# Two routed expert layers around linear attention, with residuals kept on chip

A Trainium2 kernel in raw Bass, and a series of changes to it. Each change is traced through the code, then its result is given.

The kernel takes 8192 tokens as 16 tiles of 512 and keeps the residual `x` in SBUF through an expert layer, an attention layer and a second expert layer. In an expert layer each tile is normalised, transposed and run through the shared expert, while the router scatters its rows to DRAM regions; 39 slots then load rows for the routed experts, run them and scatter the results, which `add_picks` adds back. The fp32 products of the expert layers are built from high and low `F32R` parts, made by the Scalar engine (`xT_high`, `h_high`) and the Vector engine (`xT_low`, `h_low`). Each engine walks the same tiles and slots through `over` or `over_tiles`, partly as literal iterations and partly in `Fori` pairs, and buffers alternate by `par`. Counting semaphores, whose values are computed from the tile or slot index, order every hand-over between engines and DMAs.

## The inputs

The reference program's inputs, by name, type and shape:

~~~text
L0_attn_x: float32 [32, 256, 128]
L0_attn_Wq: float32 [128, 128]
L0_attn_bq: float32 [128]
L0_attn_Wk: float32 [128, 128]
L0_attn_Wv: float32 [128, 128]
L0_attn_bv: float32 [128]
L0_attn_Wo: float32 [128, 128]
L0_attn_bo: float32 [128]
L0_ffn_shared_gate: float32 [256, 128]
L0_ffn_shared_up: float32 [256, 128]
L0_ffn_shared_down: float32 [128, 256]
L0_ffn_gate_w: float32 [8, 128, 256]
L0_ffn_up_w: float32 [8, 128, 256]
L0_ffn_down_w: float32 [8, 256, 128]
L0_ffn_router_w: float32 [8, 128]
L0_ffn_routing_bias: float32 [8]
~~~

## The kernel

This version passes the check below. Parts that the changes do not touch are left out, as marked.

~~~python
from contextlib import ExitStack
import concourse.bass as bass
from concourse import mybir
F32 = mybir.dt.float32
F32R = mybir.dt.float32r
BF16 = mybir.dt.bfloat16
I32 = mybir.dt.int32
ALU = mybir.AluOpType
ACT = mybir.ActivationFunctionType
AX_X = mybir.AxisListType.X
P = 128
SUB = 4
TT = P * SUB
EXPERTS = 9
ROUTED = EXPERTS - 1
PICKS = 2
INNER = 256
HALVES = INNER // P
WIDE = 2 * INNER + HALVES * P
HEADS = 16
HEAD = P // HEADS
EPS = 1e-5
SCALE = float(HEAD) ** -0.25
ROW = P + 1
ROUTE_STEPS = 24
MASK_STEP, PSUM_READ_STEP = 12, 20
LOGITS = slice(0, SUB * ROUTED)
RANKS = slice(64, 64 + (SUB + 1) * ROUTED)
class Ix:
    def __init__(self, t, par=None, half=None):
        self.t = t
        self.par = t % 2 if par is None else par
        self.half = t // 2 if half is None else half
    splits = False
    def at(self, d):
        return Ix(self.t + d, (self.par + d) % 2, self.half + (self.par + d) // 2)
    def is_(self, *values):
        return isinstance(self.t, int) and self.t in values
def wait_count(eng, sem, value):
    if isinstance(value, int) and value <= 0:
        return
    eng.wait_ge(sem, value)
def pairs(eng, lo, hi, body):
    with eng.Fori(lo, hi) as p:
        body(Ix(p * 2 + 1, 1, p))
        body(Ix(p * 2 + 2, 0, p + 1))
def over_tiles(eng, tiles, f, body):
    if f:
        return over(eng, tiles, body)
    def splitting(i):
        i.splits = True
        body(i)
    body(Ix(0))
    splitting(Ix(1))
    splitting(Ix(2))
    pairs(eng, 1, ROUTED // 2, splitting)
    pairs(eng, ROUTED // 2, (tiles - 3) // 2, body)
    for t in range(tiles - 3, tiles):
        body(Ix(t))
def over(eng, count, body):
    last_pair = (count - 3) // 2
    for t in range(3):
        body(Ix(t))
    pairs(eng, 1, last_pair, body)
    for t in range(2 * last_pair + 1, count):
        body(Ix(t))
def macaron(nc, x_in, w_experts, router_wT, routing_bias, w_attn, bq, bv, bo, out):
    tokens = x_in.shape[0]
    tiles = tokens // TT
    slots = PICKS * tiles + ROUTED - 1
    region = tokens + TT
    nobody = PICKS * tokens
    FFN1, ATTN, FFN2 = 0, tiles, 2 * tiles
    per_ffn = tiles + slots
    M_ATTN = per_ffn
    SLOTS_OF = (slots - slots // 2, slots // 2)
    TILES_OF = tiles // 2
    x_view = x_in.rearrange("(n b p j) d -> n p b (j d)", b=2, p=P, j=2)
    out_view = out.rearrange("(n b p j) d -> n p b (j d)", b=2, p=P, j=2)
    x_rows = nc.dram_tensor("x_rows", (ROUTED * region + TT, ROW), F32, kind="Internal").ap()
    y_rows = nc.dram_tensor("y_rows", (nobody + 2 * TT, P), F32, kind="Internal").ap()
    y_view = y_rows[0:nobody].rearrange("(n b p j w) d -> n p b (j w d)", b=2, p=P, j=2, w=PICKS)
    with ExitStack() as ctx:
        def sb(name, shape, dt=F32):
            return ctx.enter_context(nc.sbuf_tensor(name, shape, dt))
        def bank(name):
            return ctx.enter_context(nc.psum_tensor(name, [P, 512], F32))
        def sem(name):
            return ctx.enter_context(nc.semaphore(name))
        def two(name, shape, dt=F32):
            return [sb(f"{name}{i}", shape, dt) for i in range(2)]
        x = sb("x", [P, tiles, TT])
        w_raw = two("w_raw", [P, WIDE])
        w_gu = sb("w_gu", [P, EXPERTS, 2, 2 * INNER], F32R)
        w_dn = sb("w_dn", [P, EXPERTS, 2, HALVES * P], F32R)
        slot_gu = two("slot_gu", [P, 2, 2 * INNER], F32R)
        slot_dn = two("slot_dn", [P, 2, HALVES * P], F32R)
        attn_raw = sb("attn_raw", [P, 4 * P])
        attn_hi = sb("attn_hi", [P, 3 * P], F32R)
# ... lines 100 to 105 left out
        bq_col = sb("bq_col", [P, 1])
        bq_scaled = sb("bq_scaled", [P, 1])
        bv_b = sb("bv_b", [P, P])
        bo_b = sb("bo_b", [P, P])
        ident = sb("ident", [P, P])
        before = sb("before", [P, P], BF16)
        all_ones = sb("all_ones", [P, P], BF16)
        earlier = sb("earlier", [P, SUB, ROUTED, ROUTED])
        head_mask = sb("head_mask", [P, P])
        neg_half = sb("neg_half", [P, SUB])
        eps = sb("eps", [P, SUB])
        ones = sb("ones", [P, TT])
        widths = (tiles * PICKS * SUB, ROUTED, slots + 1, tiles, PICKS, SUB)
        starts = [sum(widths[:i]) for i in range(len(widths))]
        counting_i = sb("counting_i", [P, sum(widths)], I32)
        counting = sb("counting", [P, sum(widths)])
        def part(a, i):
            return a[:, starts[i]:starts[i] + widths[i]]
        def result_numbers(t):
            return part(counting, 0).rearrange("p (t n) -> p t n", t=tiles)[:, bass.ds(t, 1), :].rearrange(
                "p a (w s) -> p (a w) s", w=PICKS)
        region_start, slot_number, tile_rows, pick_number, nobody_numbers = [part(counting, i) for i in range(1, 6)]
        stats = sb("stats", [P, SUB, 6])
        mv = two("mv", [P, SUB, 2])
        var_eps = two("var_eps", [P, SUB])
        rstd = two("rstd", [P, SUB])
        xn = two("xn", [P, SUB, P])
        xT_hi = two("xT_hi", [P, TT], F32R)
        xT_lo = two("xT_lo", [P, TT], F32R)
        send = two("send", [P, PICKS, SUB, ROW])
        send_to = two("send_to", [P, PICKS, SUB], I32)
        pad = sb("pad", [P, SUB, ROW])
        RW = SUB * ROUTED
        z = sb("z", [P, RW])
        z_square = sb("z_square", [P, RW])
        z_nudge = sb("z_nudge", [P, RW])
        z_safe = sb("z_safe", [P, RW])
        z_silu = sb("z_silu", [P, RW])
        z_recip = sb("z_recip", [P, RW])
        prob = sb("prob", [P, SUB, ROUTED])
        beaten = sb("beaten", [P, SUB, ROUTED, ROUTED])
        tied = sb("tied", [P, SUB, ROUTED, ROUTED])
        rank = sb("rank", [P, SUB, ROUTED])
        mask = sb("mask", [P, SUB + 1, ROUTED], BF16)
        pick = sb("pick", [P, PICKS, SUB, ROUTED])
        pick_prob = sb("pick_prob", [P, PICKS, SUB, ROUTED])
        score = sb("score", [P, PICKS, SUB])
        total = sb("total", [P, SUB])
        inv_total = sb("inv_total", [P, SUB])
# ... lines 155 to 159 left out
        SL = slots + 1
# ... lines 161 to 173 left out
        pad_table = sb("pad_table", [1, ROUTED], I32)
        silu_g = two("silu_g", [P, TT])
        h = two("h", [P, TT])
        h_hi = two("h_hi", [P, TT], F32R)
        h_lo = two("h_lo", [P, TT], F32R)
        yT = sb("yT", [P, TT])
        y_out = two("y_out", [P, SUB, P])
        number = two("number", [P, SUB])
        moved = sb("moved", [P, SUB])
        y_to = two("y_to", [P, SUB], I32)
        anchor = sb("anchor", [P, 1])
        y_in = two("y_in", [P, SUB, PICKS, P])
        q_silu = silu_g[0][:]
        k_silu = silu_g[1][:].rearrange("p (s d) -> p s d", s=SUB)
        phi_q = two("phi_q", [P, TT])
        phi_k = sb("phi_k", [P, SUB, P])
        v_sb = h[0][:].rearrange("p (s d) -> p s d", s=SUB)
# ... lines 191 to 205 left out
        stats_done, mv_done = sem("stats_done"), sem("mv_done")
        var_eps_done, rstd_done, xn_done = sem("var_eps_done"), sem("rstd_done"), sem("xn_done")
        xT_psum, xT_hi_done, xT_lo_done = sem("xT_psum"), sem("xT_hi_done"), sem("xT_lo_done")
        logits_psum, route_step, z_silu_done = sem("logits_psum"), sem("route_step"), sem("z_silu_done")
        ranks_psum, send_done, filled_reset = sem("ranks_psum"), sem("send_done"), sem("filled_reset")
# ... lines 211 to 228 left out
        SPLIT_ROUTER, SPLIT_ATTN = 1, EXPERTS + 2
        TABLE_STEPS = 16
        def split_expert(e):
            return e + 2
        def x_tile(t):
            return x[:, bass.ds(t, 1), :].rearrange("p a n -> p (a n)")
        def x_sub(t, j):
            return x[:, bass.ds(t, 1), j * P:(j + 1) * P].rearrange("p a n -> p (a n)")
        def n_tile(f, t):
            return f * per_ffn + t
        def n_slot(f, s):
            return f * per_ffn + tiles + s
        def m_tile(f, t):
            return f * (per_ffn + tiles) + t
        def m_slot(f, s):
            return f * (per_ffn + tiles) + tiles + s
        def sent_count(f, i, each=SUB * PICKS * 16):
            return (f * TILES_OF + i.half + 1) * each
        def slot_count(f, i, each=16):
            return (f * SLOTS_OF[i.par] + i.half + 1) * each
        block = ctx.enter_context(nc.Block())
        @block.sync
        def _(sp):
            sp.dma_start(x[:, 0, :].rearrange("p (b n) -> p b n", b=2), x_view[0]).then_inc(x_first, 16)
            sp.dma_start(router_raw[:], router_wT).then_inc(router_loaded, 16)
            sp.dma_start(bias_b[:], routing_bias.partition_broadcast(P)).then_inc(router_loaded, 16)
            sp.dma_start(w_raw[0][:], w_experts[0]).then_inc(w_loaded[0], 16)
            for t in range(1, 4):
                sp.dma_start(x[:, t, :].rearrange("p (b n) -> p b n", b=2), x_view[t]).then_inc(x_some, 16)
            with sp.Fori(4, tiles) as t:
                sp.dma_start(x[:, bass.ds(t, 1), :].rearrange("p a (b n) -> p (a b) n", b=2),
                             x_view[bass.ds(t, 1)].rearrange("a p b n -> p (a b) n")).then_inc(x_rest, 16)
            sp.dma_start(attn_raw[:], w_attn).then_inc(attn_loaded, 16)
            sp.dma_start(bq_col[:], bq).then_inc(attn_loaded, 16)
            sp.dma_start(bv_b[:], bv.partition_broadcast(P)).then_inc(attn_loaded, 16)
            sp.dma_start(bo_b[:], bo.partition_broadcast(P)).then_inc(attn_loaded, 16)
            sp.wait_ge(pad_ready, 1)
            sp.dma_start(x_rows[ROUTED * region:ROUTED * region + TT].rearrange("(p j) d -> p j d", j=SUB),
                         pad[:]).then_inc(nobody_region, 16)
            def load_expert(i):
                sp.wait_ge(split_lo, i.t)
                sp.dma_start(w_raw[i.par][:], w_experts[bass.ds(i.t, 1)].rearrange("e p n -> p (e n)")
                             ).then_inc(w_loaded[i.par], 16)
            pairs(sp, 0, ROUTED // 2, load_expert)
            def load_rows(f, i):
                row = sp.value_load(row_table[0:1, bass.ds(i.t, 1)], min_val=0, max_val=ROUTED * region)
                if not i.is_(0, 1):
                    sp.wait_ge(number_done, f * slots + i.t - 1)
                sp.dma_start(send[i.par][:, 0], x_rows[bass.ds(row, TT)].rearrange("(p j) d -> p j d", j=SUB)
                             ).then_inc(rows_loaded[i.par], 16)
            def load_gate_up(f, i):
                e = sp.value_load(w_table[0:1, bass.ds(i.t, 1)], min_val=1, max_val=ROUTED)
                if not i.is_(0, 1):
                    sp.wait_ge(gu_psum, 2 * n_slot(f, i.t - 2) + 2)
                sp.dma_start(slot_gu[i.par][:].bitcast(F32).rearrange("p a n -> p (a n)"),
                             w_gu[:, bass.ds(e, 1)].bitcast(F32).rearrange("p e a n -> p (e a n)")
                             ).then_inc(gu_loaded[i.par], 16)
            def load_down(f, i):
                e = sp.value_load(w_table[0:1, bass.ds(i.t, 1)], min_val=1, max_val=ROUTED)
                if not i.is_(0, 1):
                    sp.wait_ge(down_done, 2 * n_slot(f, i.t - 2) + 2)
                sp.dma_start(slot_dn[i.par][:].bitcast(F32).rearrange("p a n -> p (a n)"),
                             w_dn[:, bass.ds(e, 1)].bitcast(F32).rearrange("p e a n -> p (e a n)")
                             ).then_inc(dn_loaded[i.par], 16)
            def load_picks(f, i):
                if f or not i.is_(0, 1):
                    sp.wait_ge(picks_added, 2 * (f * tiles + i.t) - 2)
                sp.dma_start(y_in[i.par][:].rearrange("p (b j) w d -> p b (j w d)", b=2),
                             y_view[bass.ds(i.t, 1)].rearrange("a p b n -> p (a b) n")).then_inc(y_loaded[i.par], 16)
            def store_tile(i):
                sp.wait_ge(picks_added, 2 * (tiles + i.t) + 2)
                sp.dma_start(out_view[bass.ds(i.t, 1)].rearrange("a p b n -> p (a b) n"),
                             x[:, bass.ds(i.t, 1), :].rearrange("p a (b n) -> p (a b) n", b=2)).then_inc(stored, 16)
            for f in range(2):
                if f == 0:
                    sp.wait_ge(split_lo, split_expert(ROUTED))
                sp.wait_ge(table_step, (f + 1) * TABLE_STEPS)
                for i in (Ix(0), Ix(1)):
                    load_gate_up(f, i)
                    load_down(f, i)
# ... lines 309 to 313 left out
                sp.wait_ge(nobody_region, 16)
                sp.wait_ge(sent[0], sent_count(f, Ix(tiles - 2)))
                sp.wait_ge(sent[1], sent_count(f, Ix(tiles - 1)))
                load_rows(f, Ix(0))
                load_rows(f, Ix(1))
                def slot(i):
                    if not i.is_(slots - 2, slots - 1):
# ... lines 321 to 325 left out
                over(sp, slots, slot)
                sp.wait_ge(y_sent[0], slot_count(f, Ix(slots - 1), SUB * 16))
                sp.wait_ge(y_sent[1], slot_count(f, Ix(slots - 2), SUB * 16))
                load_picks(f, Ix(0))
                load_picks(f, Ix(1))
                def ahead(i):
                    if f:
                        store_tile(i)
                    if not i.is_(tiles - 2, tiles - 1):
                        load_picks(f, i.at(2))
                over(sp, tiles, ahead)
            sp.wait_ge(stored, 16 * tiles)
        @block.gpsimd
        def _(pool):
            pool.iota(part(counting_i, 0), [[PICKS * TT, tiles], [1, PICKS], [PICKS * TT // 2, 2], [PICKS, 2]], base=0,
                      channel_multiplier=2 * PICKS).then_inc(counted, 1)
            pool.iota(part(counting_i, 1), [[region, ROUTED]], base=0, channel_multiplier=0).then_inc(counted, 1)
            pool.iota(part(counting_i, 2), [[1, slots + 1]], base=0, channel_multiplier=0).then_inc(counted, 1)
            pool.iota(part(counting_i, 3), [[TT, tiles]], base=0, channel_multiplier=0).then_inc(counted, 1)
            pool.iota(part(counting_i, 4), [[1, PICKS]], base=0, channel_multiplier=0).then_inc(counted, 1)
            pool.iota(part(counting_i, 5), [[1, SUB]], base=nobody, channel_multiplier=SUB).then_inc(counted, 1)
            pool.memset(neg_half[:], -0.5).then_inc(memsets, 1)
            pool.memset(eps[:], EPS).then_inc(memsets, 1)
            pool.memset(ident[:], 0.0).then_inc(memsets, 1)
            pool.wait_ge(memsets, 3)
            pool.affine_select(out=ident[:], in_=ident[:], compare_op=ALU.not_equal, fill=1.0, base=0,
                               pattern=[[-1, P]], channel_multiplier=1).then_inc(consts_ready, 1)
            def norm_scale(step, par):
                pool.wait_ge(mv_done, step + 1)
                pool.tensor_tensor(var_eps[par][:], mv[par][:, :, 1], eps[:], ALU.add).then_inc(var_eps_done, 1)
                pool.wait_ge(var_eps_done, step + 1)
                pool.tensor_tensor(rstd[par][:], var_eps[par][:], neg_half[:], ALU.pow).then_inc(rstd_done, 1)
            norm_scale(0, 0)
            norm_scale(1, 1)
            pool.memset(head_mask[:], 1.0).then_inc(memsets, 1)
            pool.memset(ones[:], 1.0).then_inc(memsets, 1)
            pool.memset(before[:], 1.0).then_inc(memsets, 1)
            pool.memset(all_ones[:], 1.0).then_inc(memsets, 1)
            pool.memset(anchor[:], 0.0).then_inc(memsets, 1)
            pool.wait_ge(memsets, 8)
            pool.affine_select(out=before[:], in_=before[:], compare_op=ALU.is_ge, fill=0.0, base=-1,
                               pattern=[[1, P]], channel_multiplier=-1).then_inc(consts_ready, 1)
            blocks = head_mask[:].rearrange("p (h d) -> p h d", d=HEAD)
            pool.affine_select(out=blocks, in_=blocks, compare_op=ALU.is_ge, fill=0.0, base=0,
                               pattern=[[-HEAD, HEADS], [0, HEAD]], channel_multiplier=1).then_inc(memsets, 1)
            pool.wait_ge(memsets, 9)
            pool.affine_select(out=blocks, in_=blocks, compare_op=ALU.is_ge, fill=0.0, base=HEAD - 1,
                               pattern=[[HEAD, HEADS], [0, HEAD]], channel_multiplier=-1).then_inc(consts_ready, 1)
            def anchor_waits(count):
                wait_count(pool, anchored, count)
                pool.tensor_tensor(anchor[:], eps[:, 0:1], eps[:, 0:1], ALU.add).then_inc(anchored, 1)
            ANCHORS = 2 + slots
            def ffn_tile(f):
                def body(i):
                    r = f * tiles + i.t
                    pool.wait_ge(route_step, (r + 1) * ROUTE_STEPS)
                    pool.wait_ge(send_done, r + 1)
                    if i.is_(tiles - 2, tiles - 1):
                        anchor_waits(f * ANCHORS + i.t - (tiles - 2))
                    else:
                        norm_scale((FFN2 if f else FFN1) + i.t + 2, i.par)
                    for w in range(PICKS):
                        for j in range(SUB):
                            pool.indirect_dma_start(
                                x_rows, bass.IndirectOffsetOnAxis(ap=send_to[i.par][:, w, j:j + 1], axis=0),
                                send[i.par][:, w, j, :], None).then_inc(sent[i.par], 16)
                return body
            def slot_tile(f):
                def body(i):
                    pool.wait_ge(y_to_done, f * slots + i.t + 1)
                    pool.wait_ge(y_taken, n_slot(f, i.t) + 1)
                    anchor_waits(f * ANCHORS + 2 + i.t)
                    for j in range(SUB):
                        pool.indirect_dma_start(
                            y_rows, bass.IndirectOffsetOnAxis(ap=y_to[i.par][:, j:j + 1], axis=0),
                            y_out[i.par][:, j, :], None).then_inc(y_sent[i.par], 16)
                return body
            def attention_tile(i):
                norm_scale(ATTN + i.t + 2, i.par)
                pool.wait_ge(q_silu_done, i.t + 1)
                pool.tensor_tensor(phi_q[i.par][:], q_silu, ones[:], ALU.add).then_inc(phi_q_done, 1)
                pool.wait_ge(xn_done, ATTN + i.t + 1)
                if i.is_(0):
                    pool.wait_ge(attn_loaded, 64)
                xt = x[:, bass.ds(i.t, 1), :].rearrange("p a (s d) -> p (a s) d", s=SUB)
                pool.tensor_tensor(xt, xt, bo_b[:].unsqueeze(1).to_broadcast([P, SUB, P]),
                                   ALU.add).then_inc(x_biased, 1)
            over(pool, tiles, ffn_tile(0))
            over(pool, slots, slot_tile(0))
# ... lines 415 to 420 left out
        def _(act):
            def split_high(e, par, count):
                act.wait_ge(w_loaded[par], count)
                act.activation(w_gu[:, bass.ds(e, 1), 0, :].rearrange("p e n -> p (e n)"), w_raw[par][:, 0:2 * INNER],
                               ACT.Copy)
                act.activation(w_dn[:, bass.ds(e, 1), 0, :].rearrange("p e n -> p (e n)"), w_raw[par][:, 2 * INNER:],
                               ACT.Copy).then_inc(split_hi, 1)
            def xT_high(m, par):
                act.wait_ge(xT_psum, m + 1)
                act.activation(xT_hi[par][:], tr_bank[:], ACT.Copy).then_inc(xT_hi_done, 1)
            def silu(n, c):
                act.wait_ge(gu_psum, 2 * n + c + 1)
                wait_count(act, h_done, 2 * n + c - 1)
                act.activation(silu_g[c][:], g_bank[c][:], ACT.Silu).then_inc(silu_done, 1)
            def h_high(n, c):
                act.wait_ge(h_done, 2 * n + c + 1)
                wait_count(act, down_done, 2 * n + c - 1)
                act.activation(h_hi[c][:], h[c][:], ACT.Copy).then_inc(h_hi_done, 1)
            def y_evacuate(n):
                act.wait_ge(down_done, 2 * n + 2)
                wait_count(act, y_psum, n)
                act.activation(yT[:], y_bank[:], ACT.Copy).then_inc(yT_done, 1)
            def send_rows(f, i):
                act.wait_ge(xn_done, (FFN2 if f else FFN1) + i.t + 1)
                wait_count(act, sent[i.par], sent_count(f, i.at(-2)))
                act.activation(send[i.par][:, :, :, 0:P], xn[i.par][:].unsqueeze(1).to_broadcast([P, PICKS, SUB, P]),
                               ACT.Copy).then_inc(send_done, 1)
            def route_silu(r):
                act.wait_ge(route_step, r * ROUTE_STEPS + 4)
                act.activation(z_silu[:], z_safe[:], ACT.Silu).then_inc(z_silu_done, 1)
            def y_rows_out(f, i):
                act.wait_ge(y_psum, n_slot(f, i.t) + 1)
                wait_count(act, y_sent[i.par], slot_count(f, i.at(-2), SUB * 16))
                act.activation(y_out[i.par][:].rearrange("p s d -> p (s d)"), tr_out[:], ACT.Copy).then_inc(y_taken, 1)
            def ffn_tile(f):
                def body(i):
                    n = n_tile(f, i.t)
                    last = i.is_(tiles - 1)
                    if not i.is_(0):
                        h_high(n - 1, 1)
                    if not last:
                        xT_high(m_tile(f, i.t) + 1, 1 - i.par)
                    silu(n, 0)
                    h_high(n, 0)
                    if not i.is_(0):
                        y_evacuate(n - 1)
                    if not last:
                        route_silu(f * tiles + i.t + 1)
                    silu(n, 1)
                    if not last:
                        send_rows(f, i.at(1))
                    if f == 0 and i.splits:
                        split_high(i.t, i.par, (i.half + 1) * 16)
                    if f == 0 and i.is_(tiles - 3):
                        act.wait_ge(attn_loaded, 64)
                        act.activation(attn_hi[:], attn_raw[:, 0:3 * P], ACT.Copy).then_inc(split_hi, 1)
                return body
            def slot_tile(f):
                def body(i):
                    n = n_slot(f, i.t)
                    h_high(n - 1, 1)
                    if not i.is_(slots - 1):
                        xT_high(m_slot(f, i.t) + 1, 1 - i.par)
                    silu(n, 0)
                    h_high(n, 0)
                    y_evacuate(n - 1)
                    silu(n, 1)
                    if not i.is_(0):
                        y_rows_out(f, i.at(-1))
                return body
            def ffn(f):
                over_tiles(act, tiles, f, ffn_tile(f))
                xT_high(m_slot(f, 0), 0)
                over(act, slots, slot_tile(f))
                n = n_slot(f, slots - 1)
                h_high(n, 1)
                y_evacuate(n)
                y_rows_out(f, Ix(slots - 1))
            def attention_tile(i):
                t = i.t
# ... lines 501 to 512 left out
                if not i.is_(0):
                    kvo_out(t - 1)
                xT_high(M_ATTN + t + 1, 1 - i.par)
            def kvo_out(t):
                act.wait_ge(kvo_psum, t + 1)
                wait_count(act, att_psum, t)
                act.activation(kvo_sb[:].rearrange("p b d -> p (b d)"), kvo_bank[:, 0:2 * P],
                               ACT.Copy).then_inc(kvo_done, 1)
# ... lines 521 to 524 left out
            route_silu(0)
            send_rows(0, Ix(0))
            ffn(0)
            xT_high(M_ATTN, 0)
            over(act, tiles, attention_tile)
            kvo_out(tiles - 1)
            route_silu(tiles)
            send_rows(1, Ix(0))
            ffn(1)
        @block.tensor
        def _(pe):
            def three(bank_ap, w_parts, x_parts, start, stop):
                pe.matmul(bank_ap, w_parts[0], x_parts[0], start=start, stop=False)
                pe.matmul(bank_ap, w_parts[0], x_parts[1], start=False, stop=False)
                return pe.matmul(bank_ap, w_parts[1], x_parts[0], start=False, stop=stop)
            def transpose_in(m, src):
                wait_count(pe, xT_lo_done, m)
                for j in range(SUB):
                    last = pe.transpose(tr_bank[:, j * P:(j + 1) * P], src[:, j, 0:P], ident[:])
                last.then_inc(xT_psum, 1)
            def transpose_x(m, step, par):
                pe.wait_ge(xn_done, step + 1)
                transpose_in(m, xn[par])
            def transpose_rows(f, i):
                pe.wait_ge(rows_loaded[i.par], slot_count(f, i))
                transpose_in(m_slot(f, i.t), send[i.par][:, 0])
            def router(f, t, par):
                r = f * tiles + t
# ... lines 553 to 590 left out
            def ffn_tile(f):
                def body(i):
                    n, m = n_tile(f, i.t), m_tile(f, i.t)
                    step = (FFN2 if f else FFN1) + i.t
                    last = i.is_(tiles - 1)
                    if not last:
                        transpose_x(m + 1, step + 1, 1 - i.par)
                    pe.wait_ge(xT_lo_done, m + 1)
                    if f == 0 and i.is_(0):
                        pe.wait_ge(split_lo, split_expert(0))
                    gate_up(n, 0, i.par, shared_gu)
                    if not i.is_(0):
                        down(n - 1, shared_dn)
                    if not last:
                        router(f, i.t + 1, 1 - i.par)
                    gate_up(n, 1, i.par, shared_gu)
                    if not i.is_(0):
                        transpose_y(n - 1)
                    if not last:
                        ranks(f * tiles + i.t + 1)
                return body
            def slot_tile(f):
                def body(i):
                    n = n_slot(f, i.t)
                    if not i.is_(slots - 1):
                        transpose_rows(f, i.at(1))
                    pe.wait_ge(xT_lo_done, m_slot(f, i.t) + 1)
                    pe.wait_ge(gu_loaded[i.par], slot_count(f, i))
                    gate_up(n, 0, i.par, slot_gu[i.par])
                    if i.is_(0):
                        down(n - 1, shared_dn)
                    else:
                        before_i = i.at(-1)
                        pe.wait_ge(dn_loaded[before_i.par], slot_count(f, before_i))
                        down(n - 1, slot_dn[before_i.par])
                    gate_up(n, 1, i.par, slot_gu[i.par])
                    transpose_y(n - 1)
# ... lines 628 to 636 left out
            def attention_tile(i):
                t, par = i.t, i.par
                pe.wait_ge(xT_lo_done, M_ATTN + t + 1)
                wait_count(pe, k_silu_done, t)
                wait_count(pe, v_done, t)
# ... lines 642 to 699 left out
        def _(dve):
# ... lines 701 to 708 left out
            def norm_stats(t):
                for j in range(SUB):
                    last = dve.bn_stats(stats[:, j, :], x_sub(t, j))
                last.then_inc(stats_done, 1)
            def norm_mean(par):
                for j in range(SUB):
                    last = dve.bn_aggr(mv[par][:, j, :], stats[:, j, :])
                last.then_inc(mv_done, 1)
            def normalise(step, t, par):
                dve.wait_ge(mv_done, step + 1)
                dve.wait_ge(rstd_done, step + 1)
                for j in range(SUB):
                    last = dve.tensor_scalar(xn[par][:, j, :], x_sub(t, j), mv[par][:, j, 0:1], rstd[par][:, j:j + 1],
                                             ALU.subtract, ALU.mult)
                last.then_inc(xn_done, 1)
            def xT_low(m, par):
                dve.wait_ge(xT_hi_done, m + 1)
                dve.tensor_tensor(xT_lo[par][:], tr_bank[:], xT_hi[par][:].bitcast(F32),
                                  ALU.subtract).then_inc(xT_lo_done, 1)
            def multiply(n, c):
                dve.wait_ge(silu_done, 2 * n + c + 1)
                wait_count(dve, h_lo_done, 2 * n + c - 1)
                dve.tensor_tensor(h[c][:], silu_g[c][:], u_bank[c][:], ALU.mult).then_inc(h_done, 1)
            def h_low(n, c):
                dve.wait_ge(h_hi_done, 2 * n + c + 1)
                dve.tensor_tensor(h_lo[c][:], h[c][:], h_hi[c][:].bitcast(F32), ALU.subtract).then_inc(h_lo_done, 1)
            def add_shared(n, t):
                dve.wait_ge(y_psum, n + 1)
                dve.scalar_tensor_tensor(out=x_tile(t), in0=tr_out[:], scalar=0.5, in1=x_tile(t), op0=ALU.mult,
                                         op1=ALU.add).then_inc(y_taken, 1)
            def route(f, i, steps):
                r = f * tiles + i.t
# ... lines 741 to 809 left out
            def slot_table(f):
                grid = [1, SL, ROUTED]
                dve.wait_ge(route_step, (f + 1) * tiles * ROUTE_STEPS)
                for n in range(TABLE_STEPS):
# ... lines 814 to 842 left out
                    if n == 12:
                        op = dve.scalar_tensor_tensor(out=slot_row[:], in0=slot_expert[:], scalar=float(region),
                                                      in1=slot_row[:], op0=ALU.mult, op1=ALU.add)
                    if n == 13:
                        op = dve.tensor_scalar(row_table[:], slot_row[:], float(ROUTED * region), None, ALU.min)
                    if n == 14:
                        op = dve.tensor_scalar(w_table[:], slot_expert[:], float(ROUTED - 1), 1.0, ALU.min, ALU.add)
                    if n == 15:
                        op = dve.tensor_copy(pad_table[:], filled[0:1, :])
                    op.then_inc(table_step, 1)
            def add_picks(f, i):
                dve.wait_ge(y_loaded[i.par], (f * TILES_OF + i.half + 1) * 16)
                for w in range(PICKS):
                    if w:
                        dve.wait_ge(picks_added, 2 * (f * tiles + i.t) + 1)
                    for j in range(SUB):
                        last = dve.scalar_tensor_tensor(
                            out=x_sub(i.t, j), in0=y_in[i.par][:, j, w, :],
                            scalar=weight[:, bass.ds(i.t, 1), w, j:j + 1].rearrange("p a s -> p (a s)"),
                            in1=x_sub(i.t, j), op0=ALU.mult, op1=ALU.add)
                    last.then_inc(picks_added, 1)
            def ffn_tile(f):
                def body(i):
                    t, par = i.t, i.par
                    n, m = n_tile(f, t), m_tile(f, t)
                    first, last = i.is_(0), i.is_(tiles - 1)
                    norm = not i.is_(tiles - 2, tiles - 1)
                    step = (FFN2 if f else FFN1) + t + 2
                    if norm:
                        if f == 0 and first:
                            dve.wait_ge(x_some, 48)
                        norm_stats(t + 2)
                    if not first:
                        multiply(n - 1, 1)
                    if norm:
                        dve.wait_ge(stats_done, step + 1)
                        dve.wait_ge(xn_done, step - 1)
                    if not first:
                        h_low(n - 1, 1)
                    if norm:
                        norm_mean(par)
                    if not last:
                        xT_low(m + 1, 1 - par)
                    multiply(n, 0)
                    h_low(n, 0)
                    if not last:
                        route(f, i.at(1), range(0, 5))
                    if not first:
                        add_shared(n - 1, t - 1)
                    if not last:
                        route(f, i.at(1), range(5, 12))
                    if norm:
                        if f == 0 and first:
                            dve.wait_ge(x_rest, 16 * (tiles - 4))
                        dve.wait_ge(xT_psum, m + 1)
                        dve.wait_ge(send_done, f * tiles + t + 1)
                        normalise(step, t + 2, par)
                    if not last:
                        route(f, i.at(1), range(12, ROUTE_STEPS))
                    if f == 0 and i.splits:
                        split_low(t, par)
                    if f == 0 and i.is_(tiles - 3):
                        dve.wait_ge(split_hi, SPLIT_ATTN)
                        dve.tensor_tensor(attn_lo[:], attn_raw[:, 0:3 * P], attn_hi[:].bitcast(F32),
                                          ALU.subtract).then_inc(split_lo, 1)
                        dve.tensor_scalar(bq_scaled[:], bq_col[:], SCALE, None, ALU.mult).then_inc(bq_ready, 1)
                    if i.is_(tiles - 2):
                        slot_table(f)
                return body
            def copy_number(f, i):
                dve.wait_ge(rows_loaded[i.par], slot_count(f, i))
                wait_count(dve, y_to_done, f * slots + i.t - 1)
                dve.tensor_copy(number[i.par][:], send[i.par][:, 0, :, P]).then_inc(number_done, 1)
            def result_places(f, i):
# ... lines 917 to 924 left out
                if i.par:
                    dve.tensor_tensor(y_to[1][:], moved[:], number[1][:], ALU.add).then_inc(y_to_done, 1)
                else:
                    dve.tensor_copy(y_to[0][:], number[0][:]).then_inc(y_to_done, 1)
            def slot_tile(f):
                def body(i):
                    n = n_slot(f, i.t)
                    multiply(n - 1, 1)
                    if not i.is_(0):
                        result_places(f, i.at(-1))
                    h_low(n - 1, 1)
                    if not i.is_(slots - 1):
                        xT_low(m_slot(f, i.t) + 1, 1 - i.par)
                        copy_number(f, i.at(1))
                    multiply(n, 0)
                    h_low(n, 0)
                    if i.is_(0):
                        add_shared(n - 1, tiles - 1)
                return body
            def ffn(f):
                over_tiles(dve, tiles, f, ffn_tile(f))
                xT_low(m_slot(f, 0), 0)
                copy_number(f, Ix(0))
                over(dve, slots, slot_tile(f))
                n = n_slot(f, slots - 1)
                multiply(n, 1)
                result_places(f, Ix(slots - 1))
                h_low(n, 1)
            def attention_tile(i):
# ... lines 954 to 968 left out
                dve.wait_ge(xn_done, step - 1)
                dve.tensor_scalar(phi_k[:], k_silu, 1.0, None, ALU.add).then_inc(phi_k_done, 1)
                norm_mean(par)
                for b in range(2):
                    last = dve.tensor_tensor(v_sb[:, 2 * b:2 * b + 2, :], proj_bank[b][:].rearrange(
                        "p (j n) -> p j n", j=2)[:, :, P:2 * P], bv_b[:].unsqueeze(1).to_broadcast([P, 2, P]), ALU.add)
                last.then_inc(v_done, 1)
                xT_low(M_ATTN + t + 1, 1 - par)
                if not i.is_(0):
                    add_attention(t - 1)
                dve.wait_ge(xT_psum, M_ATTN + t + 1)
                normalise(step, nt, par)
            def mask_heads(t):
                dve.wait_ge(kv_psum, t + 1)
                wait_count(dve, kvo_psum, t)
                dve.tensor_tensor(kv_sb[:], kv_bank[:, 0:2 * P].rearrange("p (b d) -> p b d", b=2),
                                  head_mask[:].unsqueeze(1).to_broadcast([P, 2, P]), ALU.mult).then_inc(kv_done, 1)
            def add_attention(t):
                dve.wait_ge(att_psum, t + 1)
                dve.wait_ge(x_biased, t + 1)
                dve.tensor_tensor(x_tile(t), att_bank[:], x_tile(t), ALU.add).then_inc(x_attended, 1)
            dve.wait_ge(x_first, 16)
            norm_stats(0)
# ... lines 992 to 1008 left out
            dve.wait_ge(split_hi, SPLIT_ROUTER)
            dve.tensor_tensor(router_lo[:], router_raw[:], router_hi[:].bitcast(F32),
                              ALU.subtract).then_inc(split_lo, 1)
            xT_low(0, 0)
            split_low(0, 0)
            normalise(1, 1, 1)
            dve.wait_ge(counting_ready, 1)
            dve.tensor_copy(pad[:, :, P], nobody_numbers).then_inc(pad_ready, 1)
            dve.tensor_copy(filled[:], region_start).then_inc(filled_reset, 1)
            dve.wait_ge(earlier_ready, 4)
            route(0, Ix(0), range(ROUTE_STEPS))
            ffn(0)
            dve.wait_ge(consts_ready, 3)
            dve.wait_ge(xT_psum, tiles)
            dve.wait_ge(send_done, tiles)
            for i in (Ix(0), Ix(1)):
                add_picks(0, i)
                dve.wait_ge(picks_added, 2 * i.t + 2)
                norm_stats(i.t)
                dve.wait_ge(stats_done, ATTN + i.t + 1)
                norm_mean(i.par)
                dve.wait_ge(mv_done, ATTN + i.t + 1)
            for i in (Ix(0), Ix(1)):
                normalise(ATTN + i.t, i.t, i.par)
            xT_low(M_ATTN, 0)
            over(dve, tiles, attention_tile)
            mask_heads(tiles - 1)
            dve.wait_ge(table_step, TABLE_STEPS)
            dve.tensor_copy(filled[:], region_start).then_inc(filled_reset, 1)
            add_attention(tiles - 1)
            route(1, Ix(0), range(ROUTE_STEPS))
            ffn(1)
            over(dve, tiles, lambda i: add_picks(1, i))
_OUT = ((32, 256, 128), "float32")
def kernel(**inputs):
    import numpy as np
    import concourse.bacc as bacc
    from concourse.bass_utils import run_bass_kernel_spmd
    a = {k: np.asarray(v) for k, v in inputs.items()}
    gate = np.concatenate([a["L0_ffn_shared_gate"].T[None], a["L0_ffn_gate_w"]])
    up = np.concatenate([a["L0_ffn_shared_up"].T[None], a["L0_ffn_up_w"]])
    down = np.concatenate([a["L0_ffn_shared_down"].T[None], a["L0_ffn_down_w"]])
    arrays = {
        "x_in": a["L0_attn_x"].reshape(-1, P),
        "w_experts": np.concatenate([gate, up, down[:, :P], down[:, P:]], axis=2),
        "router_wT": a["L0_ffn_router_w"].T,
        "routing_bias": a["L0_ffn_routing_bias"],
        "w_attn": np.concatenate([a["L0_attn_" + n].T for n in ("Wq", "Wk", "Wv", "Wo")], axis=1),
        "bq": a["L0_attn_bq"].reshape(P, 1),
# ... lines 1058 to 1062 left out
    args = [nc.dram_tensor(k, v.shape, mybir.dt.from_np(v.dtype), kind="ExternalInput").ap() for k, v in arrays.items()]
    out = nc.dram_tensor("out", (a["L0_attn_x"].size // P, P), F32, kind="ExternalOutput").ap()
# ... lines 1065 to 1068 left out
~~~

## The check

Each version is built for the chip and then run in the instruction-level simulator with its race detector on. The run must end, and the outputs must be finite and agree with the reference within bounds. A version can fail by a data race (a PSUM bank conflict among them), a semaphore race, a deadlock, NaN or inf, wrong values, a read of memory that it has not written, or a refusal by the build. The simulator fills memory that was never written with NaN and refuses most reads of bytes that still belong to an earlier tile.

## Change 1, to the kernel above

~~~diff
--- before.py
+++ after.py
@@ -51,17 +51,14 @@
         i.splits = True
         body(i)
     body(Ix(0))
-    splitting(Ix(1))
-    splitting(Ix(2))
-    pairs(eng, 1, ROUTED // 2, splitting)
+    pairs(eng, 0, ROUTED // 2, splitting)
     pairs(eng, ROUTED // 2, (tiles - 3) // 2, body)
     for t in range(tiles - 3, tiles):
         body(Ix(t))
 def over(eng, count, body):
     last_pair = (count - 3) // 2
-    for t in range(3):
-        body(Ix(t))
-    pairs(eng, 1, last_pair, body)
+    body(Ix(0))
+    pairs(eng, 0, last_pair, body)
     for t in range(2 * last_pair + 1, count):
         body(Ix(t))
 def macaron(nc, x_in, w_experts, router_wT, routing_bias, w_attn, bq, bv, bo, out):
@@ -273,6 +270,7 @@
             def load_rows(f, i):
                 row = sp.value_load(row_table[0:1, bass.ds(i.t, 1)], min_val=0, max_val=ROUTED * region)
                 if not i.is_(0, 1):
+                    sp.wait_ge(xT_psum, m_slot(f, i.t - 2) + 1)
                     sp.wait_ge(number_done, f * slots + i.t - 1)
                 sp.dma_start(send[i.par][:, 0], x_rows[bass.ds(row, TT)].rearrange("(p j) d -> p j d", j=SUB)
                              ).then_inc(rows_loaded[i.par], 16)
~~~

The change moves tiles and slots 1 and 2 from literal iterations into the first `Fori` pair in `over_tiles` and `over`, and adds an `xT_psum` wait to `load_rows`. Two things are to be checked: whether the wait values and `is_` branches computed for that first pair match what tiles 1 and 2 need, and whether `xT_psum` reaches `m_slot(f, i.t - 2) + 1` without depending on the load behind that wait.

With `p` at 0, `pairs` builds `Ix(p * 2 + 1, 1, p)` and `Ix(p * 2 + 2, 0, p + 1)`. These are (t, par, half) = (1, 1, 0) and (2, 0, 1), the triples that `Ix(1)` and `Ix(2)` compute. In a loop `is_` is false; the printed tests that name 1 are `is_(0, 1)` in the load functions, and those get 0 and 1 as literal `Ix(0)` and `Ix(1)`. `wait_count` skips a literal 0, while a loop emits it: `y_rows_out` for slots 0 and 1 of the first layer asks `y_sent` for (0 - 1 + 1) * 64 = 0. The semaphores only count up, so that wait passes.

The new wait for slot 2 asks for `m_slot(0, 0) + 1` = 17, raised by slot 0's transposes, which need slot 0's load. The next line needs `number_done` from `copy_number` of slot `i.t - 2`. On the Vector queue that copy stands behind `xT_low`, which needs `xT_high`, which needs the same `xT_psum` count. The added wait demands nothing that the following wait does not already demand, so it closes no circle.

Verdict: it passes the check.

Result: the version passed the check.

## Change 2, on top of change 1

~~~diff
--- before.py
+++ after.py
@@ -270,7 +270,6 @@
             def load_rows(f, i):
                 row = sp.value_load(row_table[0:1, bass.ds(i.t, 1)], min_val=0, max_val=ROUTED * region)
                 if not i.is_(0, 1):
-                    sp.wait_ge(xT_psum, m_slot(f, i.t - 2) + 1)
                     sp.wait_ge(number_done, f * slots + i.t - 1)
                 sp.dma_start(send[i.par][:, 0], x_rows[bass.ds(row, TT)].rearrange("(p j) d -> p j d", j=SUB)
                              ).then_inc(rows_loaded[i.par], 16)
~~~

The change removes the wait on `xT_psum` from `load_rows`, leaving the wait on `number_done` before the DMA into `send[i.par][:, 0]`. Two things are to be checked: whether `number_done` at `f * slots + i.t - 1` implies that `transpose_rows` for slot `i.t - 2` has finished reading that buffer, and whether `copy_number` has finished reading its column `P` before the DMA overwrites it.

`copy_number` raises `number_done` once per slot, so after slot s of layer f it stands at `f * slots` + s + 1. With s = `i.t - 2` that is exactly `f * slots + i.t - 1`. On the Vector engine, slot 0's copy follows `xT_low(m_slot(f, 0), 0)`, and each later one follows `xT_low(m_slot(f, i.t) + 1, 1 - i.par)` of the same slot. That `xT_low` waits for `xT_hi_done` at `m_slot` + 1, and `xT_high` raises it only after `xT_psum` reaches `m_slot` + 1.

`xT_psum` is raised by the last of four transposes. The Trainium skill, page "TensorE: Matmul & The Clock Gate", states that matmuls complete in program order, so all four reads of `send[i.par][:, 0]` are over. The Vector queue is in order, so the copy cannot pass `xT_low`'s wait, and `number_done` carries the removed condition.

The read of column `P` is the `tensor_copy` that itself carries `.then_inc(number_done, 1)`, which fires on its completion. Both readers have finished when the DMA is issued.

Verdict: it passes the check.

Result: the version passed the check.

## Change 3, to the kernel above

~~~diff
--- before.py
+++ after.py
@@ -51,9 +51,7 @@
         i.splits = True
         body(i)
     body(Ix(0))
-    splitting(Ix(1))
-    splitting(Ix(2))
-    pairs(eng, 1, ROUTED // 2, splitting)
+    pairs(eng, 0, ROUTED // 2, splitting)
     pairs(eng, ROUTED // 2, (tiles - 3) // 2, body)
     for t in range(tiles - 3, tiles):
         body(Ix(t))
~~~

The change starts the splitting loop of `over_tiles` at pair 0, so tiles 1 and 2 run inside `Fori` instead of as literal iterations, while `over` stays as it was. Two things are to be checked: whether `split_high` and `split_low` take the right expert, `w_raw` buffer and `w_loaded` count in that pair, and whether `send_rows` waits there for the `sent` count its buffer requires.

For `p` = 0 the pair is (t, par, half) = (1, 1, 0) and (2, 0, 1), as `Ix(1)` and `Ix(2)` give. `split_high(i.t, i.par, (i.half + 1) * 16)` takes expert 1 from `w_raw[1]` at `w_loaded[1]` 16, and expert 2 from `w_raw[0]` at `w_loaded[0]` 32. `load_expert` fills just so: expert 0 gave `w_loaded[0]` its first 16 and expert 2 gives the second, after `split_lo` reaches 2, which is `split_expert(0)`. `split_low(t, par)` receives the same t and par. Pairs 0 to 3 split experts 1 to 8, once each.

Tile 1 calls `send_rows` for tile 2: `i.at(1)` is (2, 0, 1) and `at(-2)` gives half 0, so it waits for `sent[0]` at 128. Tile 2 calls it for tile 3 and waits for `sent[1]` at 128. Pool issues 8 scatters of 16 per tile, so these are the full counts of tiles 0 and 1, the last users of those buffers.

Waits of value 0 that the loop now emits, such as `down_done` in `h_high(n - 1, 1)` at n = 1, hold at once.

Verdict: it passes the check.

Result: the version passed the check.

## Change 4, on top of change 2

~~~diff
--- before.py
+++ after.py
@@ -51,7 +51,9 @@
         i.splits = True
         body(i)
     body(Ix(0))
-    pairs(eng, 0, ROUTED // 2, splitting)
+    splitting(Ix(1))
+    splitting(Ix(2))
+    pairs(eng, 1, ROUTED // 2, splitting)
     pairs(eng, ROUTED // 2, (tiles - 3) // 2, body)
     for t in range(tiles - 3, tiles):
         body(Ix(t))
@@ -124,7 +126,7 @@
         region_start, slot_number, tile_rows, pick_number, nobody_numbers = [part(counting, i) for i in range(1, 6)]
         stats = sb("stats", [P, SUB, 6])
         mv = two("mv", [P, SUB, 2])
-        var_eps = two("var_eps", [P, SUB])
+        var_eps = sb("var_eps", [P, SUB])
         rstd = two("rstd", [P, SUB])
         xn = two("xn", [P, SUB, P])
         xT_hi = two("xT_hi", [P, TT], F32R)
@@ -349,9 +351,9 @@
                                pattern=[[-1, P]], channel_multiplier=1).then_inc(consts_ready, 1)
             def norm_scale(step, par):
                 pool.wait_ge(mv_done, step + 1)
-                pool.tensor_tensor(var_eps[par][:], mv[par][:, :, 1], eps[:], ALU.add).then_inc(var_eps_done, 1)
+                pool.tensor_tensor(var_eps[:], mv[par][:, :, 1], eps[:], ALU.add).then_inc(var_eps_done, 1)
                 pool.wait_ge(var_eps_done, step + 1)
-                pool.tensor_tensor(rstd[par][:], var_eps[par][:], neg_half[:], ALU.pow).then_inc(rstd_done, 1)
+                pool.tensor_tensor(rstd[par][:], var_eps[:], neg_half[:], ALU.pow).then_inc(rstd_done, 1)
             norm_scale(0, 0)
             norm_scale(1, 1)
             pool.memset(head_mask[:], 1.0).then_inc(memsets, 1)
@@ -1027,7 +1029,6 @@
                 dve.wait_ge(mv_done, ATTN + i.t + 1)
             for i in (Ix(0), Ix(1)):
                 normalise(ATTN + i.t, i.t, i.par)
-            xT_low(M_ATTN, 0)
             over(dve, tiles, attention_tile)
             mask_heads(tiles - 1)
             dve.wait_ge(table_step, TABLE_STEPS)
~~~

The change makes tiles 1 and 2 literal again in `over_tiles`, replaces the two `var_eps` buffers with one, and drops `xT_low(M_ATTN, 0)` before the attention loop. Two things are to be checked: whether each `pow` has read `var_eps` before the next `norm_scale` overwrites it, and whether `xT_lo_done` reaches `M_ATTN + 1` with `xT_lo[0]` holding the first attention tile's low part.

Pool's stream holds `norm_scale(0, 0)` and `norm_scale(1, 1)` side by side: add, pow, add, pow. Step 0's pow reads `var_eps[:]` and raises `rstd_done`. Step 1's add writes the same `var_eps[:]` after `mv_done` reaches 2. The wait on `var_eps_done` covers only step 0's add; `norm_scale` never waits for `rstd_done`, and `norm_mean`, which raises `mv_done`, reads only `stats`. `normalise`, which does wait for `rstd_done`, would order the two if it stood between the two `norm_mean` calls on the Vector queue. The Vector lines for steps 0 and 1 are left out; for steps `ATTN` and `ATTN + 1` the printed code runs both `norm_mean` calls before either `normalise`. So no semaphore puts the overwrite behind the pow's read: a data race on `var_eps`. By the Trainium skill, page "GPSIMD Engine Reference", each core finishes its own partitions' share before its next instruction, so a chip would keep this order; the race detector does not accept it.

The dropped `xT_low(M_ATTN, 0)` is a second fault. `xT_lo_done` stops at 55. The transposes for m = 56 wait for 56, so `xT_psum` cannot reach 57, `xT_hi_done` cannot reach 57, and `xT_low(M_ATTN + 1)` never runs: a deadlock. It lies after the whole first expert layer, while the two `norm_scale` calls precede tile 0, so the race is met first.

Verdict: it fails with a data race.

Result: the version failed with a data race.

~~~text
RaceCondition: Single-core race (core 0)
WRITE(var_eps) without proper synchronization with prior op READ(var_eps) which is Pool instruction #17, but this WRITE is only synchronized with Pool instructions through #16.
Prior Instruction I-1078 :  PL TensorTensor wait:S[var_eps_done]>=1 out=[dt.float32@rstd0_set:[[4, 128], [1, 4]]] in=[dt.float32@var_eps_set:[[4, 128], [1, 4]], dt.float32@neg_half_set:[[4, 128], [1, 4]]] op=AluOpType.pow  update:S[rstd_done]++1
Current Instruction I-1080 :  PL TensorTensor wait:S[mv_done]>=2 out=[dt.float32@var_eps_set:[[4, 128], [1, 4]]] in=[dt.float32@mv1_set+1:[[8, 128], [2, 4]], dt.float32@eps_set:[[4, 128], [1, 4]]] op=AluOpType.add  update:S[var_eps_done]++1
~~~

## Change 5, on top of change 2

~~~diff
--- before.py
+++ after.py
@@ -51,7 +51,9 @@
         i.splits = True
         body(i)
     body(Ix(0))
-    pairs(eng, 0, ROUTED // 2, splitting)
+    splitting(Ix(1))
+    splitting(Ix(2))
+    pairs(eng, 1, ROUTED // 2, splitting)
     pairs(eng, ROUTED // 2, (tiles - 3) // 2, body)
     for t in range(tiles - 3, tiles):
         body(Ix(t))
~~~

The change makes tiles 1 and 2 literal iterations again in `over_tiles` and starts its splitting loop at pair 1, while `over` keeps its loop from pair 0. Two things are to be checked: whether `over_tiles` still visits every tile once in order and splits experts 1 to `ROUTED` once each, and whether semaphore counts agree between engines that walk the tiles through `over_tiles` and through `over`.

`over_tiles` runs `body(Ix(0))`, then tiles 1 and 2 as literals, then `pairs(eng, 1, ROUTED // 2, splitting)` with `p` = 1 to 3 for tiles 3 to 8. Pairs 4 and 5 give tiles 9 to 12, and the last loop gives 13, 14 and 15: sixteen tiles, once each and in order. `splits` is set on tiles 1 to 8, which are experts 1 to `ROUTED`. The last odd one waits for `w_loaded[1]` at 64 and the last even one for `w_loaded[0]` at 80; four loads and five loads of 16 reach these.

Pool walks the first layer with `over`, so its tiles 1 and 2 come from `p` = 0 as (1, 1, 0) and (2, 0, 1). `Ix(1)` and `Ix(2)` on the Scalar and Vector engines hold the same triples, and the printed counts that change with the tile are computed from t, par and half. For tile 1 Pool's `norm_scale` waits for `mv_done` at 4, which the Vector engine's tile 1 raises for step 3. The tiles that these bodies' `is_` tests name, 0 and 13 to 15, are literal in both walks, so every engine takes the same branches and the counts meet.

Verdict: it passes the check.

Result: the version passed the check.
